# A change to a kernel

A Trainium2 kernel in raw Bass. Each change is traced through the code before it is run; then its result is given, and at the end why.

## The inputs

From the reference program:

~~~python
kernel_name = 'mk_cond_resid_d4_seqx_r8_183e9a'
~~~

The reference program's inputs, by name, type and shape:

~~~text
x: float32 [8, 128, 512]
itok_Bx16_0_63: int32 [8, 16]
itok_B_207_1644: int32 [8]
itok_B_0_4: int32 [8]
itok_B_0_7: int32 [8]
itok_B_2_6: int32 [8]
L0_cond_Wq: float32 [4096, 512]
L0_cond_Wk: float32 [1024, 512]
L0_cond_Wv: float32 [1024, 512]
L0_cond_Wo: float32 [512, 4096]
L0_cond_q_norm_w: float32 [128]
L0_cond_k_norm_w: float32 [128]
L0_cond_k_cache: float32 [64, 32, 8, 128]
L0_cond_v_cache: float32 [64, 32, 8, 128]
L1_cond_weight: float32 [512, 512]
L1_cond_lora_A: float32 [5, 512, 32]
L1_cond_lora_B_w: float32 [512, 32]
L2_cond_W: float32 [512, 512]
L2_cond_Wr: float32 [8, 512]
L2_cond_A: float32 [8, 16, 512]
L2_cond_B: float32 [8, 512, 16]
L3_cond_W_gate: float32 [1376, 512]
L3_cond_W_up: float32 [1376, 512]
L3_cond_W_down: float32 [512, 1376]
L3_cond_A_gate: float32 [1, 16, 16, 512]
L3_cond_B_gate: float32 [1, 16, 1376, 16]
L3_cond_A_up: float32 [1, 16, 16, 512]
L3_cond_B_up: float32 [1, 16, 1376, 16]
L3_cond_A_down: float32 [1, 16, 16, 1376]
L3_cond_B_down: float32 [1, 16, 512, 16]
~~~

## The kernel

This version passes the check below. Parts that the changes do not touch are left out, as marked.

~~~python
from contextlib import ExitStack
import numpy as np
import concourse.bass as bass
from concourse import mybir
F32 = mybir.dt.float32
F32R = mybir.dt.float32r
I32 = mybir.dt.int32
ALU = mybir.AluOpType
ACT = mybir.ActivationFunctionType
P = 128
B, S, HID = 8, 128, 512
D, HQ, HK = 128, 32, 8
REP = HQ // HK
PAGES, PSIZE, NPP = 64, 32, 16
CACHE = NPP * PSIZE
KEYS = CACHE + S
KC = KEYS // P
HALF = KEYS // 2
DC = HID // P
NT = HK * B
GW = (REP * DC + 2 * DC + REP * DC) * P
PIECES = 8
PW = GW // PIECES
WKV = REP * DC * P
WWO = WKV + 2 * DC * P
QKV_PIECES = -(-WWO // PW)
POS_END = 1645
EPS = 1e-6
NEG = -1e30
# ... lines 30 to 33 left out
ER = E * R2
F, R3 = 1376, 16
BR = B * R3
LORA3_SCALE = 0.5
FT = -(-F // P)
FP = FT * P
HB = B // 2
HT = HB * S
FW = (DC + 1) * P * 2 + HID + P
GU, DN = slice(0, 1280), slice(1280, 1920)
F_GATE, F_GATE_B, F_UP, F_UP_B, F_DOWN, F_DOWN_A = 0, 512, 640, 1152, 1280, 1792
def ds(i, n=1):
    return bass.ds(i, n)
def build(nc, t, out):
    ctx = ExitStack()
    with ctx:
        def sb(name, shape, dt=F32, where=ctx):
            return where.enter_context(nc.sbuf_tensor(name, shape, dt))
        def sem(name):
            return ctx.enter_context(nc.semaphore(name))
# ... lines 54 to 56 left out
        banks = ctx.enter_context(nc.psum_tensor("banks", [P, 8, 512], F32))
# ... lines 58 to 159 left out
        s_kvin = [sem(f"s_kvin{i}") for i in range(2)]
        x_hi, x_lo = sem("x_hi"), sem("x_lo")
        w_hi, w_lo = sem("w_hi"), sem("w_lo")
        v_hi, v_lo = sem("v_hi"), sem("v_lo")
        tab_done = sem("tab_done")
# ... lines 165 to 174 left out
        qt_done = sem("qt_done")
        qt_hi, qt_lo = sem("qt_hi"), sem("qt_lo")
        kvp_done = sem("kvp_done")
        kv_copied = sem("kv_copied")
# ... lines 179 to 214 left out
        GSTEPS = 11
# ... lines 216 to 230 left out
        def product(e, dst, lhs, rhs, first, last):
            e.matmul(dst, lhs(0), rhs(0), start=first, stop=False)
            e.matmul(dst, lhs(0), rhs(1), start=False, stop=False)
            return e.matmul(dst, lhs(1), rhs(0), start=False, stop=last)
        def steps(e, step):
            step(0, 0)
            with e.Fori(0, (NT - PIECES - 2) // 2) as i:
                step(2 * i + 1, 1)
                step(2 * i + 2, 0)
            step(NT - PIECES - 1, 1)
            with e.Fori(0, (PIECES - 2) // 2) as i:
                step(2 * i + NT - PIECES, 0, w=False)
                step(2 * i + NT - PIECES + 1, 1, w=False)
            step(NT - 2, 0, x=False, w=False)
            step(NT - 1, 1, x=False, w=False, nxt=False)
        def tiles(e, half, step):
            odd = (half * FT) % 2
            step(1, 1 - odd)
            step(2, odd)
            with e.Fori(0, (FT - 3) // 2) as i:
                step(2 * i + 3, 1 - odd)
                step(2 * i + 4, odd)
        def settle(e, k):
            e.tensor_tensor(spare[:, k:k + 1], ident[:, 0:1], ident[:, 0:1], ALU.mult)
        @block.sync
        def _(sp):
            def load_x(n, par):
                sp.dma_start(x_raw[:, par, :], t["xT"][ds(n % B), :, :].rearrange("a p n -> p (a n)")).then_inc(s_xin[par], 16)
            def load_w(m, par):
                sp.dma_start(w_raw[:, par, :], t["w_att"][ds(m), :, :].rearrange("a p n -> p (a n)")).then_inc(s_win[par], 16)
            def load_kv(n, par, used=False):
                g, b = n // B, n % B
                _, pages = nc.values_load_multi_w_load_instructions(
                    t["pages"][ds(b), :], engines=[sp.engine], min_val=0, max_val=PAGES - 1,
                    skip_runtime_bounds_check_because="page numbers are below PAGES")
                if used:
                    sp.wait_ge(v_lo, n - 1)
                    sp.wait_ge(kt_done, n - 1)
                for j, page in enumerate(pages):
                    a = PSIZE * (j % 4)
                    sp.dma_start(kv_raw[a:a + PSIZE, par, j // 4, :],
                                 t["kv"][ds(g), ds(page), :, :].rearrange("g a s n -> s (g a n)")).then_inc(s_kvin[par], 16)
# ... lines 273 to 285 left out
            load_kv(0, 0)
            for m in range(2, PIECES):
                sp.wait_ge(w_lo, m - 1)
                load_w(m, m % 2)
            sp.dma_start(acc[:], t["x"].rearrange("b s n -> s b n")).then_inc(s_acc0, 16)
            load_kv(1, 1)
            sp.wait_ge(x_lo, 1)
            load_x(2, 0)
            sp.wait_ge(w_lo, PIECES - 1)
            load_w(PIECES, 0)
            def step(n, par, x=True, w=True):
                if w:
                    sp.wait_ge(w_lo, n + PIECES)
                    load_w(n + 1 + PIECES, 1 - par)
                if x:
                    sp.wait_ge(x_lo, n + 2)
                    load_x(n + 3, 1 - par)
                load_kv(n + 2, par, True)
            last_w = NT - PIECES - 1
            step(0, 0)
            with sp.Fori(0, (last_w - 1) // 2) as i:
# ... lines 307 to 338 left out
            def load_fw(m, ft, par):
                raw = fw_raw[par]
                def load(lo, hi, src, done):
                    sp.dma_start(raw[:, lo:hi], t["fw"][src, ds(ft), :, :].rearrange("a p n -> p (a n)")).then_inc(done, 16)
                if not (isinstance(m, int) and m < 2):
                    sp.wait_ge(gu_lo, m - 1)
                load(F_GATE, F_GATE_B, 0, s_gu[par])
                load(F_UP, F_UP_B, 1, s_gu[par])
                sp.dma_start(raw[:, F_GATE_B:F_GATE_B + P], gu_b[:, 0, ds(ft * P, P)]).then_inc(s_gu[par], 16)
                sp.dma_start(raw[:, F_UP_B:F_UP_B + P], gu_b[:, 1, ds(ft * P, P)]).then_inc(s_gu[par], 16)
                if not (isinstance(m, int) and m < 2):
                    sp.wait_ge(dn_lo, m - 1)
                load(F_DOWN, F_DOWN_A, 2, s_dn[par])
# ... lines 352 to 362 left out
        def _(pool):
            def x_low(n, par):
                pool.wait_ge(x_hi, n + 1)
                pool.tensor_tensor(x_pair[par][:, 1], x_raw[:, par, :].rearrange("p (c n) -> p c n", c=DC),
                                   x_pair[par][:, 0].bitcast(F32), ALU.subtract).then_inc(x_lo, 1)
            def w_low(m, par):
                at = (m % (2 * PIECES)) * PW
                pool.wait_ge(w_hi, m + 1)
                pool.tensor_tensor(w_pair[:, 1, ds(at, PW)], w_raw[:, par, :],
                                   w_pair[:, 0, ds(at, PW)].bitcast(F32), ALU.subtract).then_inc(w_lo, 1)
            def v_low(n, par):
                pool.wait_ge(v_hi, n + 1)
                pool.tensor_tensor(v_pair[par][:, 1], kv_raw[:, par, :, D:2 * D],
                                   v_pair[par][:, 0].bitcast(F32), ALU.subtract).then_inc(v_lo, 1)
            def q_norm(n, par):
                pool.wait_ge(q_sq, n + 1)
                settle(pool, 0)
                pool.tensor_scalar(q_se[:], q_ss[:], D * EPS, None, ALU.add).then_inc(q_eps, 1)
                pool.wait_ge(q_eps, n + 1)
                pool.tensor_tensor(q_rs[par][:], q_se[:], half_neg[:], ALU.pow).then_inc(q_rsd, 1)
            def k_norm(n):
                pool.wait_ge(k_sq, n + 1)
                settle(pool, 1)
                pool.tensor_scalar(k_se[:], k_ss[:], D * EPS, None, ALU.add).then_inc(k_eps, 1)
                pool.wait_ge(k_eps, n + 1)
                pool.tensor_tensor(k_rs[:], k_se[:], half_neg[:, 0:1], ALU.pow).then_inc(k_rsd, 1)
            def q_rotate(n):
                pool.wait_ge(q_mul, 2 * n + 2)
                h = D // 2
                pool.tensor_tensor(q_cos[:, :, 0:h], q_cos[:, :, 0:h], q_sin[:, :, h:D], ALU.add)
                pool.tensor_tensor(q_cos[:, :, h:D], q_cos[:, :, h:D], q_sin[:, :, 0:h], ALU.add).then_inc(q_rot, 1)
            def k_rotate(n, par):
                pool.wait_ge(k_mul, 2 * n + 2)
                h = D // 2
                dst = kv_raw[:, par, KC - 1, 0:D]
                pool.tensor_tensor(dst[:, 0:h], k_cos[:, 0:h], k_sin[:, h:D], ALU.add)
                pool.tensor_tensor(dst[:, h:D], k_cos[:, h:D], k_sin[:, 0:h], ALU.add).then_inc(k_rot, 1)
            pool.memset(mask[:, :, CACHE:KEYS], 0.0)
            pool.memset(half_neg[:], -0.5).then_inc(halves, 1)
            x_low(0, 0)
            for m in range(QKV_PIECES):
                w_low(m, m % 2)
            pool.wait_ge(halves, 1)
            k_norm(0)
            k_rotate(0, 0)
            q_rotate(0)
            q_norm(0, 0)
            x_low(1, 1)
            for m in range(QKV_PIECES, PIECES):
                w_low(m, m % 2)
            def step(n, par, x=True, w=True, nxt=True):
                v_low(n, par)
                if nxt:
                    k_norm(n + 1)
                    k_rotate(n + 1, 1 - par)
                if w:
                    w_low(n + PIECES, par)
                if nxt:
                    q_rotate(n + 1)
                    q_norm(n + 1, 1 - par)
                if x:
                    x_low(n + 2, par)
            steps(pool, step)
            pool.wait_ge(s_w1, 16)
            pool.memset(a1_pair[:].rearrange("p k c n -> p (k c n)").bitcast(F32), 0.0).then_inc(a1_zero, 1)
            def a1_low(b):
                pool.wait_ge(a1_hi, b + 1)
                pool.tensor_tensor(a1_pair[:, 1, :, 0:R1], a1_raw[:, ds(b), :, :].rearrange("p b c r -> p (b c) r"),
                                   a1_pair[:, 0, :, 0:R1].bitcast(F32), ALU.subtract).then_inc(a1_lo, 1)
            a1_low(0)
            with pool.Fori(1, B) as b:
                a1_low(b)
            def fw_low(m, par, cols, hi_sem, lo_sem):
                pool.wait_ge(hi_sem, m + 1)
                pool.tensor_tensor(fw_pair[par][:, 1, cols], fw_raw[par][:, cols], fw_pair[par][:, 0, cols].bitcast(F32),
                                   ALU.subtract).then_inc(lo_sem, 1)
            def ff_step(m, par):
                fw_low(m, par, GU, gu_hi, gu_lo)
                fw_low(m - 1, 1 - par, DN, dn_hi, dn_lo)
            fw_low(0, 0, GU, gu_hi, gu_lo)
            for half in range(2):
                if half:
                    ff_step(FT, FT % 2)
                tiles(pool, half, lambda ft, par: ff_step(half * FT + ft, par))
            fw_low(2 * FT - 1, 1, DN, dn_hi, dn_lo)
        @block.scalar
        def _(act):
            def copy_q(n):
                act.wait_ge(q_done, n + 1)
                if not (isinstance(n, int) and n == 0):
                    act.wait_ge(q_mul, 2 * n)
                act.activation(q_sb[:].rearrange("p h d -> p (h d)"), q_ps, ACT.Copy).then_inc(q_copied, 1)
                act.wait_ge(q_copied, n + 1)
                for h in range(REP):
                    last = act.activation(q_ps[:, h * D:(h + 1) * D], q_sb[:, h, :], ACT.Square, accum_out=q_ss[:, h:h + 1])
                last.then_inc(q_sq, 1)
            def copy_kv(n, par):
                act.wait_ge(kvp_done, n + 1)
                if not (isinstance(n, int) and n < 2):
                    act.wait_ge(v_lo, n - 1)
                    act.wait_ge(kt_done, n - 1)
                act.activation(kv_raw[:, par, KC - 1, :], misc_ps[:, 0:2 * D], ACT.Copy).then_inc(kv_copied, 1)
                act.wait_ge(kv_copied, n + 1)
                act.activation(squares[:], kv_raw[:, par, KC - 1, 0:D], ACT.Square, accum_out=k_ss[:]).then_inc(k_sq, 1)
            def x_high(n, par):
                act.wait_ge(s_xin[par], 16 * (n // 2 + 1))
                if not (isinstance(n, int) and n < 2):
                    act.wait_ge(kvp_done, n - 1)
                act.activation(x_pair[par][:, 0], x_raw[:, par, :].rearrange("p (c n) -> p c n", c=DC),
                               ACT.Copy).then_inc(x_hi, 1)
            def v_high(n, par):
                act.wait_ge(s_kvin[par], 16 * NPP * (n // 2 + 1))
                if not (isinstance(n, int) and n < 2):
                    act.wait_ge(pv_done, n - 1)
                act.activation(v_pair[par][:, 0], kv_raw[:, par, :, D:2 * D], ACT.Copy).then_inc(v_hi, 1)
            def qt_high(n):
                act.wait_ge(qt_done, n + 1)
                act.activation(qt_pair[:, 0].rearrange("p h n -> p (h n)"), q_ps, ACT.Copy).then_inc(qt_hi, 1)
            def kt_high(n):
                act.wait_ge(kt_done, n + 1)
                act.activation(kt_pair[:, 0], kt_ps, ACT.Copy).then_inc(kt_hi, 1)
            def o_high(n):
                act.wait_ge(pv_done, n + 1)
                act.activation(o_pair[:, 0].rearrange("p h n -> p (h n)"), misc_ps, ACT.Copy).then_inc(o_hi, 1)
            def pt_high(n, h):
                act.wait_ge(t_done, REP * n + h + 1)
                act.activation(pt_pair[:, 0, h].rearrange("p c n -> p (c n)"), pt_ps, ACT.Copy).then_inc(pt_hi, 1)
            def exponent(n, par, h):
                act.wait_ge(biased, REP * n + h + 1)
                act.wait_ge(q_rsd, n + 1)
                act.activation(prob[:, h, :], prob[:, h, :], ACT.Exp, bias=nbias[:, h:h + 1],
                               scale=q_rs[par][:, h:h + 1], accum_out=psum_row[:, h:h + 1]).then_inc(exped, 1)
            def step(n, par, x=True, w=True, nxt=True):
                first = isinstance(n, int) and n == 0
                exponent(n, par, 0)
                exponent(n, par, 1)
                v_high(n, par)
                if not first:
                    o_high(n - 1)
                pt_high(n, 0)
                exponent(n, par, 2)
                if nxt:
                    copy_kv(n + 1, 1 - par)
                if x:
                    x_high(n + 2, par)
                pt_high(n, 1)
                if nxt:
                    copy_q(n + 1)
                    kt_high(n + 1)
                pt_high(n, 2)
                exponent(n, par, 3)
                if nxt:
                    qt_high(n + 1)
                pt_high(n, 3)
            x_high(0, 0)
            copy_kv(0, 0)
            copy_q(0)
            x_high(1, 1)
            kt_high(0)
            qt_high(0)
            steps(act, step)
            o_high(NT - 1)
            def to_high(dst, src, done, count, hi_sem, scale=1.0):
                act.wait_ge(done, count)
                act.activation(dst, src, ACT.Copy, scale=scale).then_inc(hi_sem, 1)
            to_high(w1_pair[:, 0].rearrange("p c n -> p (c n)"), w12_raw[:], s_w1, 16, w12_hi)
            act.wait_ge(s_small, 16 * 7)
            act.activation(b1_pair[:, 0], b1_raw[:], ACT.Copy)
            act.activation(ra_pair[:, 0], ra_raw[:], ACT.Copy)
            act.activation(b2_pair[:, 0], b2_raw[:], ACT.Copy).then_inc(sm_hi, 1)
            def x1t_high(b):
                to_high(x1t_pair[:, 0].rearrange("p c n -> p (c n)"), banks[:, 0, :], x1t_done, b + 1, x1t_hi)
            def x2t_high(b):
                to_high(x2t_pair[:, 0].rearrange("p c n -> p (c n)"), banks[:, 3, :], x2t_done, b + 1, x2t_hi)
            def low_high(b):
                to_high(low_pair[:, 0], banks[0:R1, 1, 0:P], low_done, b + 1, low_hi, LORA1_SCALE)
            def keep(x_sb, b, done, kept):
                to_high(acc[:, ds(b), :].rearrange("p b n -> p (b n)"), x_sb[:], done, b + 1, kept)
            def stage(b, nxt=True, after=True):
                act.wait_ge(gates, GSTEPS * b + 2)
                act.activation(expl[:], logits[:], ACT.Exp).then_inc(exp_done, 1)
                if nxt:
                    low_high(b + 1)
                    keep(x2_sb, b + 1, x2_done, x2_kept)
                to_high(hgt_pair[:, 0], banks[:, 5, 0:P], hgt_done, b + 1, hgt_hi)
                if nxt:
                    x2t_high(b + 1)
                if after:
                    x1t_high(b + 2)
                keep(x3_sb, b, x3_done, x3_kept)
                to_high(x3t_pair[:, 0, :, ds(b * S, S)], banks[:, 7, :].rearrange("p (c n) -> p c n", c=DC),
                        x3t_done, b + 1, x3t_hi)
            x1t_high(0)
            low_high(0)
            to_high(w2_pair[:, 0].rearrange("p c n -> p (c n)"), w12_raw[:], s_w2, 16, w12_hi)
            keep(x2_sb, 0, x2_done, x2_kept)
            x2t_high(0)
            x1t_high(1)
            with act.Fori(0, B - 2) as b:
                stage(b)
            stage(B - 2, after=False)
            stage(B - 1, nxt=False, after=False)
            act.wait_ge(x3t_lo, B)
            act.wait_ge(s_ffs, 16 * 6 * B)
            act.activation(db_pair[:, 0], d_b[:], ACT.Copy).then_inc(db_hi, 1)
            for k in range(2):
                to_high(ga_pair[k][:, 0], ga_f[:, k], ga_got, k + 1, ga_hi)
            def gu_high(m, par):
                act.wait_ge(s_gu[par], 16 * 4 * (m // 2 + 1))
                if not (isinstance(m, int) and m < 2):
                    act.wait_ge(u_done, m - 1)
                act.activation(fw_pair[par][:, 0, GU], fw_raw[par][:, GU], ACT.Copy).then_inc(gu_hi, 1)
            def dn_high(m, par):
                act.wait_ge(s_dn[par], 16 * 2 * (m // 2 + 1))
                if not (isinstance(m, int) and m < 2):
                    act.wait_ge(down_done, m - 1)
                act.activation(fw_pair[par][:, 0, DN], fw_raw[par][:, DN], ACT.Copy).then_inc(dn_hi, 1)
            def swish(m, par):
                act.wait_ge(g_done, m + 1)
                act.activation(sig[:], g_ps, ACT.Sigmoid).then_inc(sig_done, 1)
                to_high(act_pair[par][:, 0], act_f[:], act_done, m + 1, act_hi)
            def lora_high(pair, done, n, hi_sem):
                to_high(pair[:, 0], own_f[:].rearrange("p b n -> p (b n)"), done, n, hi_sem)
            def ff_step(m, par):
                gu_high(m, par)
                dn_high(m - 1, 1 - par)
                swish(m - 1, 1 - par)
# ... lines 590 to 602 left out
        def _(dve):
            def q_rope(n):
                b = n % B
                dve.wait_ge(q_copied, n + 1)
                if not (isinstance(n, int) and n == 0):
                    dve.wait_ge(qt_done, n)
                for k, dst in enumerate((q_cos, q_sin)):
                    tab = tabs[:, ds(b), k, :].broadcast_to([P, REP, D])
                    dve.tensor_tensor(dst[:], q_sb[:], tab, ALU.mult).then_inc(q_mul, 1)
            def k_rope(n, par):
                b = n % B
                dve.wait_ge(k_rsd, n + 1)
                if not (isinstance(n, int) and n == 0):
                    dve.wait_ge(k_rot, n)
                for k, dst in enumerate((k_cos, k_sin)):
                    dve.scalar_tensor_tensor(out=dst[:], in0=kv_raw[:, par, KC - 1, 0:D], scalar=k_rs[:, 0:1],
                                             in1=tabs[:, ds(b), 2 + k, :].rearrange("p a d -> p (a d)"),
                                             op0=ALU.mult, op1=ALU.mult).then_inc(k_mul, 1)
            def low(hi_sem, count, pair, src, lo_sem):
                dve.wait_ge(hi_sem, count)
                dve.tensor_tensor(pair[1], src, pair[0].bitcast(F32), ALU.subtract).then_inc(lo_sem, 1)
            def qt_low(n):
                low(qt_hi, n + 1, [qt_pair[:, k].rearrange("p h n -> p (h n)") for k in range(2)], q_ps, qt_lo)
            def kt_low(n):
                low(kt_hi, n + 1, [kt_pair[:, k] for k in range(2)], kt_ps, kt_lo)
            def o_low(n):
                low(o_hi, n + 1, [o_pair[:, k].rearrange("p h n -> p (h n)") for k in range(2)], misc_ps, o_lo)
            def pt_low(n, h):
                low(pt_hi, REP * n + h + 1, [pt_pair[:, k, h].rearrange("p c n -> p (c n)") for k in range(2)],
                    pt_ps, pt_lo)
            def mask_max(n, par, h):
                dve.wait_ge(scored, REP * n + h + 1)
                if h == 0:
                    dve.wait_ge(mask_done, n + 1)
                if not (isinstance(n, int) and n == 0):
                    dve.wait_ge(t_done, REP * (n - 1) + h + 1)
                settle(dve, 12 + h)
                two = prob[:, h, :].rearrange("p (a n) -> p a n", a=2)
                dve.tensor_tensor_reduce(out=two, in0=score_ps[h % 2][:, :, 0:HALF],
                                         in1=mask[:, par, :].rearrange("p (a n) -> p a n", a=2),
                                         scale=1.0, scalar=-3e38, op0=ALU.add, op1=ALU.max,
                                         accum_out=smax[:, h:h + 1]).then_inc(masked, 1)
                dve.wait_ge(masked, REP * n + h + 1)
                dve.wait_ge(q_rsd, n + 1)
                dve.tensor_scalar(nbias[:, h:h + 1], smax[:, h:h + 1], q_rs[par][:, h:h + 1], -1.0,
                                  ALU.mult, ALU.mult).then_inc(biased, 1)
            def normalise(n, h):
                dve.wait_ge(exped, REP * n + h + 1)
                dve.reciprocal(rsum[:, h:h + 1], psum_row[:, h:h + 1]).then_inc(recip, 1)
                dve.wait_ge(recip, REP * n + h + 1)
                dve.tensor_scalar(prob[:, h, :], prob[:, h, :], rsum[:, h:h + 1], None,
                                  ALU.mult).then_inc(normed, 1)
            def make_mask(n, par):
                if not (isinstance(n, int) and n < 2):
                    dve.wait_ge(masked, REP * (n - 1))
                dve.tensor_scalar(mask[:, par, 0:CACHE], iota[:], seq_f[:, ds(n % B)], NEG, ALU.is_ge,
                                  ALU.mult).then_inc(mask_done, 1)
            def w_high(m, par):
                dve.wait_ge(s_win[par], 16 * (m // 2 + 1))
                if not (isinstance(m, int) and m < PIECES):
                    dve.wait_ge(kvp_done, m - PIECES + 1)
                dve.tensor_scalar(w_pair[:, 0, ds((m % (2 * PIECES)) * PW, PW)], w_raw[:, par, :], 1.0, None,
                                  ALU.mult).then_inc(w_hi, 1)
            def add_attention(n):
                dve.wait_ge(wo_done, n + 1)
                dst = acc[:, ds(n % B), :].rearrange("p a n -> p (a n)")
                dve.tensor_tensor(dst, misc_ps, dst, ALU.add).then_inc(added, 1)
            dve.wait_ge(s_trig, 16 * (B + 1))
            h = D // 2
            cos, sin = trig[:, :, 0:h], trig[:, :, h:D]
            for k in range(2):
                scale = 1.0 if k == 0 else float(D) ** 0.5
                for j, (src, sign, tab) in enumerate(((cos, 1, 0), (cos, 1, 0), (sin, 1, 1), (sin, -1, 1))):
                    half = slice(h * (j % 2), h * (j % 2) + h)
                    last = dve.scalar_tensor_tensor(
                        out=tabs[:, :, 2 * k + tab, half], in0=src, scalar=sign * scale,
                        in1=wnorm[:, k, half].unsqueeze(1).broadcast_to([P, B, h]), op0=ALU.mult, op1=ALU.mult)
            last.then_inc(tab_done, 1)
            dve.wait_ge(s_const, 48)
            dve.tensor_copy(seq_f[:], seq_i[:]).then_inc(seq_done, 1)
            for m in range(QKV_PIECES):
                w_high(m, m % 2)
            dve.wait_ge(seq_done, 1)
            dve.wait_ge(halves, 1)
            make_mask(0, 0)
            dve.wait_ge(tab_done, 1)
            k_rope(0, 0)
            q_rope(0)
            for m in range(QKV_PIECES, PIECES):
                w_high(m, m % 2)
            kt_low(0)
            qt_low(0)
            dve.wait_ge(s_acc0, 16)
            def step(n, par, x=True, w=True, nxt=True):
                first = isinstance(n, int) and n == 0
                mask_max(n, par, 0)
                mask_max(n, par, 1)
                normalise(n, 0)
                normalise(n, 1)
                if nxt:
                    make_mask(n + 1, 1 - par)
                if not first:
                    o_low(n - 1)
                mask_max(n, par, 2)
                pt_low(n, 0)
                normalise(n, 2)
                if w:
                    w_high(n + PIECES, par)
                if nxt:
                    k_rope(n + 1, 1 - par)
                pt_low(n, 1)
                if nxt:
                    q_rope(n + 1)
                mask_max(n, par, 3)
                if nxt:
                    kt_low(n + 1)
                pt_low(n, 2)
                normalise(n, 3)
                if nxt:
                    qt_low(n + 1)
                if not first:
                    add_attention(n - 1)
                pt_low(n, 3)
            steps(dve, step)
            o_low(NT - 1)
            add_attention(NT - 1)
            def flat(ap):
                return ap.rearrange("p c n -> p (c n)")
            low(w12_hi, 1, [flat(w1_pair[:, k]) for k in range(2)], w12_raw[:], w12_lo)
            dve.wait_ge(sm_hi, 1)
            dve.tensor_tensor(b1_pair[:, 1], b1_raw[:], b1_pair[:, 0].bitcast(F32), ALU.subtract)
            dve.tensor_tensor(ra_pair[:, 1], ra_raw[:], ra_pair[:, 0].bitcast(F32), ALU.subtract)
            dve.tensor_tensor(b2_pair[:, 1], b2_raw[:], b2_pair[:, 0].bitcast(F32), ALU.subtract).then_inc(sm_lo, 1)
            dve.tensor_copy(lang_f[:], lang_i[:]).then_inc(lang_done, 1)
            dve.wait_ge(lang_done, 1)
            for b in range(B):
                last = dve.tensor_scalar(lbias[:, b, :], experts[:], lang_f[:, b:b + 1], LANG_BIAS,
                                         ALU.is_equal, ALU.mult)
            last.then_inc(lbias_done, 1)
            dve.wait_ge(s_a1, 16 * B)
            dve.wait_ge(a1_zero, 1)
            def begin_a(b):
                if not (isinstance(b, int) and b == 0):
                    dve.wait_ge(low_done, b)
                    dve.wait_ge(x2_done, b)
                dve.tensor_scalar(a1_pair[:, 0, :, 0:R1], a1_raw[:, ds(b), :, :].rearrange("p b c r -> p (b c) r"),
                                  1.0, None, ALU.mult).then_inc(a1_hi, 1)
                dve.tensor_scalar(x1_sb[:], acc[:, ds(b), :].rearrange("p b n -> p (b n)"), 1.0, None,
                                  ALU.mult).then_inc(x1_done, 1)
            def x1t_low(b):
                low(x1t_hi, b + 1, [flat(x1t_pair[:, k]) for k in range(2)], banks[:, 0, :], x1t_lo)
            def lora1_low(b):
                dve.wait_ge(low_hi, b + 1)
                dve.scalar_tensor_tensor(out=low_pair[:, 1], in0=banks[0:R1, 1, 0:P], scalar=LORA1_SCALE,
                                         in1=low_pair[:, 0].bitcast(F32), op0=ALU.mult,
                                         op1=ALU.subtract).then_inc(low_lo, 1)
            def end_a(b):
                dve.wait_ge(y1_done, b + 1)
                if not (isinstance(b, int) and b == 0):
                    dve.wait_ge(x2_kept, b)
                dve.tensor_tensor(x2_sb[:], banks[:, 2, :], x1_sb[:], ALU.add).then_inc(x2_done, 1)
            def gate_start(b):
                n = GSTEPS * b
                dve.wait_ge(hl_done, b + 1)
                dve.tensor_tensor(logits[:], banks[:, 4, 0:E], lbias[:, ds(b), :].rearrange("p b e -> p (b e)"),
                                  ALU.add).then_inc(gates, 1)
                dve.wait_ge(gates, n + 1)
                dve.tensor_reduce(top[:], logits[:], mybir.AxisListType.X, ALU.max).then_inc(top_done, 1)
                dve.wait_ge(top_done, b + 1)
                dve.tensor_scalar(logits[:], logits[:], top[:], None, ALU.subtract).then_inc(gates, 1)
# ... lines 773 to 798 left out
            def end_b(b):
                dve.wait_ge(y2_done, b + 1)
                dve.wait_ge(x2_kept, b + 1)
                if not (isinstance(b, int) and b == 0):
                    dve.wait_ge(x3_kept, b)
                dve.tensor_tensor(x3_sb[:], banks[:, 6, :], acc[:, ds(b), :].rearrange("p b n -> p (b n)"),
                                  ALU.add).then_inc(x3_done, 1)
            def x2t_low(b):
                low(x2t_hi, b + 1, [flat(x2t_pair[:, k]) for k in range(2)], banks[:, 3, :], x2t_lo)
# ... lines 808 to 842 left out
            for k in range(2):
                low(ga_hi, k + 1, [ga_pair[k][:, j] for j in range(2)], ga_f[:, k], ga_lo)
            def own(src, half):
                return dve.tensor_tensor(own_f[:], src.rearrange("p (b n) -> p b n", b=HB),
                                         own_rows[:, half * HB:(half + 1) * HB].unsqueeze(2).broadcast_to([P, HB, S]),
                                         ALU.mult)
            def gated(m, par):
                dve.wait_ge(sig_done, m + 1)
                dve.tensor_tensor(gsig[:], g_ps, sig[:], ALU.mult).then_inc(gsig_done, 1)
                dve.wait_ge(gsig_done, m + 1)
                dve.wait_ge(u_done, m + 1)
                if not (isinstance(m, int) and m == 0):
                    dve.wait_ge(act_lo, m)
                dve.tensor_tensor(act_f[:], u_ps, gsig[:], ALU.mult).then_inc(act_done, 1)
                low(act_hi, m + 1, [act_pair[par][:, k] for k in range(2)], act_f[:], act_lo)
            def gate_up_lora(n, used=None):
                dve.wait_ge(tg_done, n + 1)
                if used:
                    dve.wait_ge(*used)
                own(tg_ps, n // 2).then_inc(tg_own, 1)
                low(tg_hi, n + 1, [tg_pair[n % 2][:, j] for j in range(2)], own_f[:].rearrange("p b n -> p (b n)"), tg_lo)
            def down_lora(half, used):
                dve.wait_ge(down_done, (half + 1) * FT)
                dve.wait_ge(*used)
                own(t_ps, half).then_inc(td_own, 1)
                low(td_hi, half + 1, [td_pair[:, j] for j in range(2)], own_f[:].rearrange("p b n -> p (b n)"), td_lo)
            def add_ffn(half):
                for b in range(half * HB, (half + 1) * HB):
                    dve.wait_ge(ffn_done, b + 1)
                    dve.tensor_tensor(acc[:, b, :], ffn_bank[b % HB], acc[:, b, :], ALU.add).then_inc(ffn_added, 1)
            gate_up_lora(0)
            gate_up_lora(1, (tg_lo, 1))
            gated(0, 0)
            tiles(dve, 0, gated)
            gate_up_lora(2, (tg_lo, 2))
            down_lora(0, (tg_lo, 3))
            gate_up_lora(3, (td_lo, 1))
            gated(FT, FT % 2)
            add_ffn(0)
            tiles(dve, 1, lambda ft, par: gated(FT + ft, par))
            down_lora(1, (tg_lo, 4))
            add_ffn(1)
        @block.tensor
        def _(pe):
            def group_at(n):
                return ((n // B) % 2) * GW
            def project_q(n, par, part):
                if part == 0 and not (isinstance(n, int) and n == 0):
                    pe.wait_ge(qt_lo, n)
                at = group_at(n)
                for c in range(2 * part, 2 * part + 2):
                    last = product(pe, q_ps, lambda k: x_pair[par][:, k, c, :],
                                   lambda k: w_pair[:, k, ds(at + c * REP * P, REP * P)], c == 0, c == DC - 1)
                if part == 1:
                    last.then_inc(q_done, 1)
            def project_kv(n, par):
                pe.wait_ge(x_lo, n + 1)
                pe.wait_ge(w_lo, (n // B) * PIECES + QKV_PIECES)
                if isinstance(n, int) and n == 1:
                    pe.wait_ge(kv_copied, 1)
                elif not (isinstance(n, int) and n == 0):
                    pe.wait_ge(o_lo, n - 1)
                at = group_at(n) + WKV
                for c in range(DC):
                    last = product(pe, misc_ps[:, 0:2 * D], lambda k: x_pair[par][:, k, c, :],
                                   lambda k: w_pair[:, k, ds(at + c * 2 * D, 2 * D)], c == 0, c == DC - 1)
                last.then_inc(kvp_done, 1)
            def transpose_q(n):
                pe.wait_ge(q_rot, n + 1)
                pe.wait_ge(q_sq, n + 1)
                for h in range(REP):
                    last = pe.transpose(q_ps[:, h * P:(h + 1) * P], q_cos[:, h, :], ident[:])
                last.then_inc(qt_done, 1)
            def transpose_cached_k(n, par):
                pe.wait_ge(s_kvin[par], 16 * NPP * (n // 2 + 1))
                if not (isinstance(n, int) and n == 0):
                    pe.wait_ge(masked, REP * (n - 1) + 3)
                for c in range(KC - 1):
                    pe.transpose(kt_ps[:, c * P:(c + 1) * P], kv_raw[:, par, c, 0:D], ident[:])
            def transpose_new_k(n, par):
                pe.wait_ge(k_rot, n + 1)
                pe.transpose(kt_ps[:, CACHE:KEYS], kv_raw[:, par, KC - 1, 0:D], ident[:]).then_inc(kt_done, 1)
            def scores(n, h):
                if h == 0:
                    pe.wait_ge(qt_lo, n + 1)
                    pe.wait_ge(kt_lo, n + 1)
                elif h > 1:
                    pe.wait_ge(masked, REP * n + h - 1)
                elif not (isinstance(n, int) and n == 0):
                    pe.wait_ge(masked, REP * n)
                for a in range(2):
                    last = product(pe, score_ps[h % 2][:, a, 0:HALF], lambda k: qt_pair[:, k, h, :],
                                   lambda k: kt_pair[:, k, a * HALF:(a + 1) * HALF], True, True)
                last.then_inc(scored, 1)
            def transpose_p(n, h):
                pe.wait_ge(normed, REP * n + h + 1)
                if not (isinstance(n, int) and n == 0 and h == 0):
                    pe.wait_ge(pt_lo, REP * n + h)
                for c in range(KC):
                    last = pe.transpose(pt_ps[:, c * P:(c + 1) * P], prob[:, h, c * P:(c + 1) * P], ident[:])
                last.then_inc(t_done, 1)
            def values(n, par):
                pe.wait_ge(pt_lo, REP * (n + 1))
                pe.wait_ge(v_lo, n + 1)
                for c in range(KC):
                    last = product(pe, misc_ps.rearrange("p (h n) -> p h n", h=REP),
                                   lambda k: v_pair[par][:, k, c, :], lambda k: pt_pair[:, k, :, c, :],
                                   c == 0, c == KC - 1)
                last.then_inc(pv_done, 1)
            def project_out(n, part, steady=True):
                if part == 0:
                    pe.wait_ge(o_lo, n + 1)
                    if steady:
                        pe.wait_ge(kv_copied, n + 3)
                    pe.wait_ge(w_lo, (n // B) * PIECES + PIECES)
                at = group_at(n) + WWO
                for h in range(2 * part, 2 * part + 2):
                    last = product(pe, misc_ps, lambda k: o_pair[:, k, h, :],
                                   lambda k: w_pair[:, k, ds(at + h * HID, HID)], h == 0, h == REP - 1)
                if part == 1:
                    last.then_inc(wo_done, 1)
            def step(n, par, x=True, w=True, nxt=True):
                first = isinstance(n, int) and n == 0
                scores(n, 0)
                scores(n, 1)
                if not first:
                    values(n - 1, 1 - par)
                scores(n, 2)
                transpose_p(n, 0)
                if nxt:
                    project_kv(n + 1, 1 - par)
                    project_q(n + 1, 1 - par, 0)
                transpose_p(n, 1)
                if nxt:
                    project_q(n + 1, 1 - par, 1)
                scores(n, 3)
                if nxt:
                    transpose_cached_k(n + 1, 1 - par)
                    transpose_new_k(n + 1, 1 - par)
                transpose_p(n, 2)
                if not first:
                    project_out(n - 1, 0, nxt)
                if nxt:
                    transpose_q(n + 1)
                if not first:
                    project_out(n - 1, 1)
                transpose_p(n, 3)
            pe.wait_ge(s_const, 48)
            project_kv(0, 0)
            project_q(0, 0, 0)
            project_q(0, 0, 1)
            transpose_cached_k(0, 0)
            transpose_new_k(0, 0)
            transpose_q(0)
            steps(pe, step)
            values(NT - 1, 1)
            project_out(NT - 1, 0, False)
            project_out(NT - 1, 1)
            def transpose4(bank, src):
                for c in range(DC):
                    last = pe.transpose(bank[:, c * P:(c + 1) * P], src[:, c * P:(c + 1) * P], ident[:])
                return last
            def linear(dst, xt, w, stop):
                for c in range(DC):
                    last = product(pe, dst, lambda k: xt[:, k, c, :], lambda k: w[:, k, c, :], c == 0,
                                   stop and c == DC - 1)
                return last
            def x1_transpose(b):
                pe.wait_ge(x1_done, b + 1)
                transpose4(banks[:, 0, :], x1_sb).then_inc(x1t_done, 1)
            def lora1(b):
                pe.wait_ge(x1t_lo, b + 1)
                pe.wait_ge(a1_lo, b + 1)
                for c in range(DC):
                    last = product(pe, banks[:, 1, 0:P], lambda k: a1_pair[:, k, c, :], lambda k: x1t_pair[:, k, c, :],
                                   c == 0, c == DC - 1)
                last.then_inc(low_done, 1)
            def block1(b):
                linear(banks[:, 2, :], x1t_pair, w1_pair, False)
                pe.wait_ge(low_lo, b + 1)
                product(pe, banks[:, 2, :], lambda k: low_pair[:, k, :], lambda k: b1_pair[:, k, :],
                        False, True).then_inc(y1_done, 1)
            def x2_transpose(b):
                pe.wait_ge(x2_done, b + 1)
                transpose4(banks[:, 3, :], x2_sb).then_inc(x2t_done, 1)
            def stage(b, nxt=True, after=True):
                pe.wait_ge(x2t_lo, b + 1)
                linear(banks[:, 4, 0:E + ER], x2t_pair, ra_pair, True).then_inc(hl_done, 1)
                if nxt:
                    lora1(b + 1)
                    block1(b + 1)
                pe.wait_ge(gates, GSTEPS * b + GSTEPS)
                pe.transpose(banks[:, 5, 0:P], hg[:].rearrange("p e r -> p (e r)"), ident[:]).then_inc(hgt_done, 1)
                linear(banks[:, 6, :], x2t_pair, w2_pair, False)
                if nxt:
                    x2_transpose(b + 1)
                pe.wait_ge(hgt_lo, b + 1)
                product(pe, banks[:, 6, :], lambda k: hgt_pair[:, k, :], lambda k: b2_pair[:, k, :],
                        False, True).then_inc(y2_done, 1)
# ... lines 1042 to 1058 left out
            def tokens(half):
                return slice(half * HT, (half + 1) * HT)
            def gate_up_lora(half, k):
                if half == 0:
                    pe.wait_ge(ga_lo, k + 1)
                if half or k:
                    pe.wait_ge(tg_own, 2 * half + k)
                for c in range(DC):
                    last = product(pe, tg_ps, lambda j: ga_pair[k][:, j, c, :], lambda j: x3t_pair[:, j, c, tokens(half)],
                                   c == 0, c == DC - 1)
                last.then_inc(tg_done, 1)
            def gate_up(half, m, par):
                pe.wait_ge(gu_lo, m + 1)
                for k, dst, at, at_b, sem_read, sem_done in ((0, g_ps, F_GATE, F_GATE_B, gsig_done, g_done),
                                                             (1, u_ps, F_UP, F_UP_B, act_done, u_done)):
                    if not (isinstance(m, int) and m == 0):
                        pe.wait_ge(sem_read, m)
                    for c in range(DC):
                        product(pe, dst, lambda j: fw_pair[par][:, j, at + c * P:at + (c + 1) * P],
                                lambda j: x3t_pair[:, j, c, tokens(half)], c == 0, False)
                    if isinstance(m, int) and m == half * FT:
                        pe.wait_ge(tg_lo, 2 * half + k + 1)
                    product(pe, dst, lambda j: fw_pair[par][:, j, at_b:at_b + P], lambda j: tg_pair[k][:, j, :],
                            False, True).then_inc(sem_done, 1)
            def down(m, par, start=False, stop=False):
                pe.wait_ge(dn_lo, m + 1)
                pe.wait_ge(act_lo, m + 1)
                if isinstance(m, int) and m == FT:
                    pe.wait_ge(ffn_added, HB)
                    pe.wait_ge(td_own, 1)
                for j in range(HB):
                    product(pe, ffn_bank[j], lambda k: act_pair[par][:, k, j * S:(j + 1) * S],
                            lambda k: fw_pair[par][:, k, F_DOWN:F_DOWN_A], start, False)
                product(pe, t_ps, lambda k: fw_pair[par][:, k, F_DOWN_A:FW], lambda k: act_pair[par][:, k, :],
                        start, stop).then_inc(down_done, 1)
            def down_lora(half):
                pe.wait_ge(td_lo, half + 1)
                for j in range(HB):
                    product(pe, ffn_bank[j], lambda k: td_pair[:, k, j * S:(j + 1) * S], lambda k: db_pair[:, k, :],
                            False, True).then_inc(ffn_done, 1)
            def ff_tiles(half):
                def ff_step(ft, par):
                    gate_up(half, half * FT + ft, par)
                    down(half * FT + ft - 1, 1 - par, start=isinstance(ft, int) and ft == 1)
                tiles(pe, half, ff_step)
            gate_up_lora(0, 0)
# ... lines 1105 to 1116 left out
def rope_rows():
    inv = (1.0 / 10000.0 ** (np.arange(0, D, 2, dtype=np.float64) / D)).astype(np.float32)
    pos = np.arange(POS_END - 1 + S, dtype=np.float32)
    angle = (pos[:, None] * inv[None, :]).astype(np.float64)
    return np.concatenate([np.cos(angle), np.sin(angle)], 1).astype(np.float32)
def kernel(**inputs):
# ... lines 1123 to 1126 left out
    def by_partition(w, cols):
        return w.reshape(cols, DC, P).transpose(2, 1, 0)
# ... lines 1129 to 1132 left out
    wo = i["L0_cond_Wo"].reshape(HID, HK, REP, D).transpose(1, 3, 2, 0).reshape(HK, P, -1)
    w_att = np.concatenate([wq, wkv, wo], 2).reshape(HK, P, PIECES, PW).transpose(0, 2, 1, 3).reshape(NT, P, PW)
    kv = np.stack([i["L0_cond_k_cache"], i["L0_cond_v_cache"]], 3)
    kv = kv.transpose(2, 0, 1, 3, 4).reshape(HK, PAGES, PSIZE, 2 * D)
# ... lines 1137 to 1150 left out
    def padded(a, axis):
        wide = [(0, 0)] * a.ndim
        wide[axis] = (0, FP - F)
        return np.pad(a, wide)
# ... lines 1155 to 1176 left out
    t = {k: nc.dram_tensor(f"in_{k}", v.shape, mybir.dt.from_np(v.dtype), kind="ExternalInput").ap()
         for k, v in arrays.items()}
    out = nc.dram_tensor("out_x", (B, S, HID), F32, kind="ExternalOutput").ap()
# ... lines 1180 to 1183 left out
~~~

## The check

Each version is built for the chip and then run in the instruction-level simulator with its race detector on. The run must end, and the outputs must be finite and agree with the reference within bounds. A version can fail by a data race, a semaphore race, a deadlock, NaN or inf, wrong values, a read of memory that it has not written, or a refusal by the build. The simulator fills memory that was never written with NaN and refuses most reads of bytes that still belong to an earlier tile.

## Change 1, to the kernel above

~~~diff
--- before.py
+++ after.py
@@ -412,13 +412,12 @@
                 w_low(m, m % 2)
             def step(n, par, x=True, w=True, nxt=True):
                 v_low(n, par)
-                if nxt:
+                if w:
+                    w_low(n + PIECES, par)
+                if nxt:
+                    q_rotate(n + 1)
                     k_norm(n + 1)
                     k_rotate(n + 1, 1 - par)
-                if w:
-                    w_low(n + PIECES, par)
-                if nxt:
-                    q_rotate(n + 1)
                     q_norm(n + 1, 1 - par)
                 if x:
                     x_low(n + 2, par)
@@ -452,6 +451,7 @@
                 if not (isinstance(n, int) and n == 0):
                     act.wait_ge(q_mul, 2 * n)
                 act.activation(q_sb[:].rearrange("p h d -> p (h d)"), q_ps, ACT.Copy).then_inc(q_copied, 1)
+            def square_q(n):
                 act.wait_ge(q_copied, n + 1)
                 for h in range(REP):
                     last = act.activation(q_ps[:, h * D:(h + 1) * D], q_sb[:, h, :], ACT.Square, accum_out=q_ss[:, h:h + 1])
@@ -501,22 +501,24 @@
                     o_high(n - 1)
                 pt_high(n, 0)
                 exponent(n, par, 2)
-                if nxt:
-                    copy_kv(n + 1, 1 - par)
                 if x:
                     x_high(n + 2, par)
+                if nxt:
+                    copy_q(n + 1)
                 pt_high(n, 1)
                 if nxt:
-                    copy_q(n + 1)
-                    kt_high(n + 1)
+                    copy_kv(n + 1, 1 - par)
+                    square_q(n + 1)
                 pt_high(n, 2)
                 exponent(n, par, 3)
                 if nxt:
                     qt_high(n + 1)
+                    kt_high(n + 1)
                 pt_high(n, 3)
             x_high(0, 0)
             copy_kv(0, 0)
             copy_q(0)
+            square_q(0)
             x_high(1, 1)
             kt_high(0)
             qt_high(0)
@@ -709,17 +711,16 @@
                 if w:
                     w_high(n + PIECES, par)
                 if nxt:
+                    q_rope(n + 1)
+                pt_low(n, 1)
+                mask_max(n, par, 3)
+                if nxt:
                     k_rope(n + 1, 1 - par)
-                pt_low(n, 1)
-                if nxt:
-                    q_rope(n + 1)
-                mask_max(n, par, 3)
-                if nxt:
-                    kt_low(n + 1)
                 pt_low(n, 2)
                 normalise(n, 3)
                 if nxt:
                     qt_low(n + 1)
+                    kt_low(n + 1)
                 if not first:
                     add_attention(n - 1)
                 pt_low(n, 3)
@@ -970,20 +971,19 @@
                 scores(n, 2)
                 transpose_p(n, 0)
                 if nxt:
+                    project_q(n + 1, 1 - par, 0)
+                    project_q(n + 1, 1 - par, 1)
+                transpose_p(n, 1)
+                if nxt:
                     project_kv(n + 1, 1 - par)
-                    project_q(n + 1, 1 - par, 0)
-                transpose_p(n, 1)
-                if nxt:
-                    project_q(n + 1, 1 - par, 1)
                 scores(n, 3)
-                if nxt:
-                    transpose_cached_k(n + 1, 1 - par)
-                    transpose_new_k(n + 1, 1 - par)
                 transpose_p(n, 2)
                 if not first:
                     project_out(n - 1, 0, nxt)
                 if nxt:
+                    transpose_cached_k(n + 1, 1 - par)
                     transpose_q(n + 1)
+                    transpose_new_k(n + 1, 1 - par)
                 if not first:
                     project_out(n - 1, 1)
                 transpose_p(n, 3)
~~~

### Trace

1. The hunks, in order.
- Pool `step`: `w_low(n + PIECES)` and `q_rotate(n + 1)` move ahead of `k_norm`/`k_rotate`; `x_low(n + 2)` stays last.
- Scalar: `copy_q` is split. `square_q` holds the `q_copied` wait, the Square writes into `q_ps`, and `q_sq`.
- Scalar `step`: order becomes x_high, copy_q, pt_high 1, copy_kv, square_q, pt_high 2, exponent 3, qt_high, kt_high. The prologue gains `square_q(0)`.
- Vector `step`: q_rope, pt_low 1, mask_max 3, k_rope; kt_low goes after qt_low.
- Tensor `step`: both halves of `project_q(n + 1)` precede `transpose_p(n, 1)`, and `project_kv(n + 1)` follows it. The cached-K transposes follow `project_out(n-1, 0)`, and the new-K transpose follows `transpose_q`.

2. Does the pool order form a cycle? At n=1, `q_rotate(2)` waits `q_mul >= 6`. That needs `q_rope(2)`, which waits `q_copied >= 3` and `qt_done >= 2`. `copy_q(2)` waits `q_done >= 3` and `q_mul >= 4`; the product follows transpose_p(1,0). None of these needs k_norm(2), so the pool move closes.

3. Does the scalar order block? `copy_kv(2)` waits `kvp_done >= 3`, `v_lo >= 1`, `kt_done >= 1`. project_kv(2) sits after transpose_p(1,1), which needs `pt_lo >= 5`, from pt_high(1,0) issued earlier. `square_q(2)` waits `q_copied >= 3`, already issued. `transpose_q` keeps `pe.wait_ge(q_sq, n + 1)`, so the Square writes to `q_ps` precede the transposes. No cycle.

4. Vector: `k_rope(2)` waits `k_rsd >= 3`, from copy_kv(2), whose Square gives `k_sq`. The scalar queue reaches this without pt_low(1,2). `mask_max(1, 3)` needs scores(1,3), after project_kv(2) on the tensor queue, whose `o_lo >= 1` comes from `o_low(0)` earlier in that step. This closes.

5. Tensor tail: project_out(0,0) in step 1 waits `kv_copied >= 3`, from copy_kv(2), already reachable. `transpose_q(2)` and `transpose_new_k(2)` wait `q_rot >= 3` and `k_rot >= 3`, both produced upstream. `kt_ps` is rewritten after `masked >= 7`, as before. The last trip, n=63, has nxt=False, so nothing moved is executed there.

6. Reuse of `x_pair`: `x_high(n + 2)` waits `kvp_done >= n + 1`. project_kv(n) now follows project_q(n), and the Trainium skill's tensor page says MATMULs complete in program order, so that count covers both readers. Closed.

7. What orders project_q's own reads of `x_pair`? It reads `x_pair[par][:, k, c, :]` for k = 0 and 1. Its only wait is `pe.wait_ge(qt_lo, n)`. The wait for the input, `pe.wait_ge(x_lo, n + 1)`, is in project_kv. Previously project_kv(n+1) ran first; now it runs after both halves.

8. Test at step 0. project_q(1) reads `x_pair[1]`, both halves. The low half is written by pool `x_low(1, 1)`, issued after `q_norm(0, 0)`. Tensor waits met so far include x_lo 1 (project_kv(0)), qt_lo 1, kt_lo 1, masked 1, normed 1, and project_q's qt_lo 1. Does any carry x_low(1)? normed 1 comes through exped 1, which needs `q_rsd >= 1`; that increment belongs to q_norm(0), ahead of x_low(1). It says nothing of the later instruction. No other pool result issued after x_low(1) is consumed by this point: v_low(0) is first awaited by values(0) in step 1.

9. Test a middle trip, n=10. project_q(11) needs x_low(11), the last pool instruction of step 9. Waits reached: values(9) needs `v_lo >= 10`, from v_low(9) at the start of pool step 9; exponent(10,0) needs `q_rsd >= 11`, just before x_low(11). Via the sync queue, load_x(12) waits `x_lo >= 11`, which is x_low(10). Nothing gives `x_lo >= 12`. The pair's high half is written by the scalar engine ahead of exponent(10,0), but the low half remains unordered.

10. Weights for project_q(8): PW = 5120/8 = 640, QKV_PIECES = ceil(3072/640) = 5, so `w_lo >= 13` is wanted. w_low(12) is issued in pool step 4, long before q_norm(7), whose count reaches the tensor queue in step 7. Only the `x_pair` input is exposed there.

11. Weighing: no cycle appears, and every other moved access stays ordered. The pool's write of `x_pair[1][:, 1]` and the tensor read in project_q(1) have no ordering edge, already in step 0, and this recurs each trip. In time the write probably lands early, so values might come out right, but a race detector is expected to report the unordered pair in SBUF. The forecast is a data race.

Verdict before the run: it fails with a data race (chance of passing: 4 in 100).

### Result

The version failed with a data race.

~~~text
RaceCondition: Single-core race (core 0)
READ(x_pair0) without proper synchronization with prior op WRITE(x_pair0) which is Pool instruction #40, but this READ is only synchronized with Pool instructions through #39.
Prior Instruction I-2488 :  PL TensorTensor wait:S[x_hi]>=3 out=[dt.float32r@x_pair0_set+512:[[1024, 128], [1, 512]]] in=[dt.float32@x_raw_set:[[1024, 128], [1, 512]], dt.float32@x_pair0_set:[[1024, 128], [1, 512]]] op=AluOpType.subtract  update:S[x_lo]++1
Current Instruction I-5066 :  PE Matmult out=[dt.float32@banks_set+3072:[[4096, 128], [1, 512]]] in=[dt.float32r@w_pair_set:R[PE_tmp_5056][[20480, 128], [1, 512]], dt.float32r@x_pair0_set+512:[[1024, 128], [1, 128]]] start_tensor_calc=False stop_tensor_calc=False tile_size=(128, 128) tile_position=(0, 0) 
Prior Instruction Traceback:
  File
~~~

## Trying a fix

Step 7 found it: `project_q` has no `x_lo` wait. The unordered write, Pool #40 with `x_hi` >= 3, is `x_low(2, 0)`, and I-5066 is `project_q(2)`. Step 8's tile is covered: `load_w(7)` needs `w_low(5)`, and `w_high(7)` precedes `qt_low(0)`. Part 0 must wait.

~~~diff
--- before.py
+++ after.py
@@ -889,4 +889,6 @@
                 return ((n // B) % 2) * GW
             def project_q(n, par, part):
+                if part == 0:
+                    pe.wait_ge(x_lo, n + 1)
                 if part == 0 and not (isinstance(n, int) and n == 0):
                     pe.wait_ge(qt_lo, n)
~~~

The count `n + 1` covers `x_low(n)` and, through `x_hi`, the high half; part 1 follows on the same queue. `x_low(n + 1)` ends Pool step n - 1 and needs nothing from the waiting product, so no cycle arises. `project_kv` keeps its wait for the prologue. Weights stay ordered as step 10 says. The remaining risk is a second race among the reordered `misc_ps` or `kt_ps` accesses, whose waits appear to hold. Chance of passing: 88 in 100.

The patched version passed the check.

The pass confirms that one `x_lo` wait in `project_q` part 0 closes the reported race and brings no deadlock; the patched version was not run on a chip. It cures the fault and gives up none of the change's moves. `project_kv` keeps its own `x_lo` wait. `project_q` still has no `w_lo` wait of its own. Step 10 shows the weights of `project_q(8)` ordered, those of the later groups are ordered alike, and `project_kv(0, 0)` has waited for the first group's. "ends Pool step n - 1" leaves out `x_low(1, 1)`, which is in the prologue.

## Why change 1 failed

The deciding rule is from the Trainium skill's architecture page: engines run independently and synchronise only through semaphores. Before the change `project_kv` ran first, and its `x_lo` wait covered both readers by tensor queue order. A chip could therefore multiply in the failing version with the low half left by `x_low(0, 0)`. How often that would happen is not run.

The trace in hindsight. The forecast of a data race was right. Steps 7 and 9 decided it, and both hold.

Step 8 is false: "No other pool result issued after x_low(1) is consumed by this point". `load_w(7)` waits for `w_lo >= 6`, which is `w_low(5)`, issued after `x_low(1, 1)`. `w_high(7)` waits for that load and precedes `qt_low(0)`, so `qt_lo >= 1` already orders the read in step 0.

Step 11 repeats the error with "already in step 0". The first exposed read is `project_q(2, 0, 0)` in step 1, on `x_pair0`, not `x_pair[1]`.

Step 6 is too general with "project_kv(n) now follows project_q(n)": in the prologue, of the patched version too, `project_kv(0, 0)` still runs before `project_q(0, ...)`. There `x_high(2)` is safe because `exponent(0, 0)`, earlier on its queue, depends on the finished `project_q(0, ...)`. The result settles that the read was unordered, but not whether values would have gone wrong.

To carry over. When two readers on one queue are swapped, check whether the input's wait sits inside the one that used to run first. Before naming the first bad trip, follow indirect edges too, such as a load gated on a later Pool result.
